# Recurrence step split by halves: hidden-state PSUM layout, per-half hand-off semaphores, order of the high-part matmuls, and a new interleaving table for the surrounding layer work

A Trainium2 kernel in raw Bass, reviewed for correctness before it was run.

## The reference

~~~python
import numpy as np
import jax
import jax.numpy as jnp
def _softmax(x, axis=-1):
    return jax.nn.softmax(x, axis=axis)
def _gelu(x):
    return jax.nn.gelu(x, approximate=True)
def _silu(x):
    return jax.nn.silu(x)
def _sigmoid(x):
    return jax.nn.sigmoid(x)
def _layernorm(x, axis=-1, eps=1e-05):
    m = jnp.mean(x, axis=axis, keepdims=True)
    v = jnp.var(x, axis=axis, keepdims=True)
    return (x - m) / jnp.sqrt(v + eps)
def _scatter_add(tgt, idx, src, axis=0):
    return tgt.at[idx].add(src)
def _segment_sum(src, seg, n):
    return jax.ops.segment_sum(src, seg, n)
kernel_name = 'mk_cond_resid_d2_seqx_r2_79a8fd'
def setup_inputs(seed: int=0):
    np.random.seed(seed)
    _w = jnp.asarray
    def _rec_inputs():
        import jax
        import jax.numpy as jnp
        _rk = jax.random.key(seed)
        x = -0.000125 + 0.9999 * jax.random.normal(jax.random.fold_in(_rk, 1), (32, 512, 512), jnp.float32)
        _lenS = 512 - jax.random.randint(jax.random.fold_in(_rk, 7), (32,), 0, max(1, 512 // 4) + 1, jnp.int32)
        _lenS2 = 512 - jax.random.randint(jax.random.fold_in(_rk, 8), (32,), 0, max(1, 512 // 4) + 1, jnp.int32)
        cond_1024 = 0.00513981 + 1.0024 * jax.random.normal(jax.random.fold_in(_rk, 11), (32, 512), jnp.float32)
        return (x, cond_1024)
    x, cond_1024 = _rec_inputs()
    def _L0_cond_setup():
        import jax, jax.numpy as jnp
        import numpy as np
        IN_FEATURES = 512
        OUT_FEATURES = 512
        BATCH = 32
        SEQ = 512
        EPS = 1e-08
        key = jax.random.key(seed)
        k1, k2, k3 = jax.random.split(key, 3)
        Efou = jax.random.normal(k1, (BATCH, SEQ, IN_FEATURES), dtype=jnp.float32)
        y = jax.random.normal(k2, (BATCH, IN_FEATURES), dtype=jnp.float32)
        weight = jax.random.normal(k3, (IN_FEATURES, OUT_FEATURES), dtype=jnp.float32)
        return {'Efou': Efou, 'y': y, 'weight': weight}
    _L0_cond_all = _L0_cond_setup()
    _L0_cond_in = {k: v for k, v in _L0_cond_all.items() if k in ('weight',)}
    del _L0_cond_all
    def _L1_cond_setup():
        import jax, jax.numpy as jnp
        import numpy as np
        import math
        N, T, D, H = (128, 256, 512, 512)
        key = jax.random.key(seed)
        k1, k2, k3, k4 = jax.random.split(key, 4)
        x = jax.random.normal(k1, (N, T, D), dtype=jnp.float32)
        h0 = jax.random.normal(k2, (N, H), dtype=jnp.float32)
        Wx = jax.random.normal(k3, (D, H), dtype=jnp.float32) / math.sqrt(D)
        Wh = jax.random.normal(k4, (H, H), dtype=jnp.float32) / math.sqrt(H)
        b = jnp.zeros((H,), dtype=jnp.float32)
        return {'x': x, 'h0': h0, 'Wx': Wx, 'Wh': Wh, 'b': b}
    _L1_cond_all = _L1_cond_setup()
    _L1_cond_in = {k: v for k, v in _L1_cond_all.items() if k in ('Wx', 'Wh', 'b')}
    del _L1_cond_all
    return {'x': x, 'cond_1024': cond_1024, 'L0_cond_weight': _L0_cond_in['weight'], 'L1_cond_Wx': _L1_cond_in['Wx'], 'L1_cond_Wh': _L1_cond_in['Wh'], 'L1_cond_b': _L1_cond_in['b']}
def reference(x, cond_1024, L0_cond_weight, L1_cond_Wx, L1_cond_Wh, L1_cond_b):
    import jax
    import jax.numpy as jnp
    def _L0_cond_ref(Efou, y, weight):
        import jax, jax.numpy as jnp
        import numpy as np
        IN_FEATURES = 512
        OUT_FEATURES = 512
        BATCH = 32
        SEQ = 512
        EPS = 1e-08
        scale = 1.0 / np.sqrt(np.float32(weight.shape[0]))
        ys = y * scale
        d = jax.lax.rsqrt(jnp.einsum('bi,io->bo', ys * ys, weight * weight) + EPS)
        out = jnp.einsum('bsi,io->bso', Efou * ys[:, None, :], weight) * d[:, None, :]
        return out
    def _L1_cond_ref(x, h0, Wx, Wh, b):
        import jax, jax.numpy as jnp
        import numpy as np
        import math
        N, T, D, H = (128, 256, 512, 512)
        xw = jnp.einsum('ntd,dh->nth', x, Wx) + b
        def step(h_prev, xw_t):
            h_next = jnp.tanh(xw_t + h_prev @ Wh)
            return (h_next, h_next)
        _, hs = jax.lax.scan(step, h0, jnp.swapaxes(xw, 0, 1))
        return jnp.swapaxes(hs, 0, 1)
    x = x + _L0_cond_ref(x, cond_1024, L0_cond_weight)
    x = x + _L1_cond_ref(x, cond_1024, L1_cond_Wx, L1_cond_Wh, L1_cond_b)
    return x
_drawn_inputs = setup_inputs
def setup_inputs(seed=0):
    import zlib
    import numpy as np
    out = dict(_drawn_inputs(seed))
    spreads = {'L1_cond_b': (0.0, 0.1)}
    factors = {}
    for name, (base, spread) in spreads.items():
        noise = np.random.default_rng([zlib.crc32(name.encode()), seed]).standard_normal(out[name].shape)
        drawn = base * np.exp(spread * noise) if base else spread * noise
        out[name] = jnp.asarray(drawn.astype(out[name].dtype))
    for name, factor in factors.items():
        out[name] = (out[name] * factor).astype(out[name].dtype)
    return out
~~~

## The kernel before

This version passed the check below.

~~~python
from contextlib import ExitStack
import concourse.bass as bass
from concourse import mybir
FP32 = mybir.dt.float32
FP32R = mybir.dt.float32r
FP16 = mybir.dt.float16
I32 = mybir.dt.int32
ALU = mybir.AluOpType
ACT = mybir.ActivationFunctionType
AX = mybir.AxisListType
P = 128
SQ = 32
EPS = 1e-8
LO = 1024.0
STEPS = 16
GROUP = 4
NG = STEPS // GROUP
STAGES = 3
def i_is(value, number):
    return isinstance(value, int) and value == number
def cond_resid_kernel(nc, x, cond, w0, wx, wh, bias, out):
    B, SEQ, F = x.shape
    FC = F // P
    NQ = P // SQ
    COLS = STEPS * B
    GCOLS = GROUP * B
    NBLK = SEQ // STEPS
    assert B == SQ and COLS == 512 and F == NQ * P and FC == NQ
    YSCALE = float(1.0 / F ** 0.5)
    HALVES = (slice(0, FC // 2), slice(FC // 2, FC))
    PAIR = 2 * GROUP
    x_blocks = x.rearrange("b (i t) (q n) -> i q b t n", t=STEPS, q=NQ)
    out_pairs = out.rearrange("b (j t) (q n) -> j q b t n", t=PAIR, q=NQ)
    with ExitStack() as ctx:
        def sb(name, shape, dt=FP32):
            return ctx.enter_context(nc.sbuf_tensor(name, shape, dt))
        def pb(name, shape=(P, 512)):
            return ctx.enter_context(nc.psum_tensor(name, list(shape), FP32))
        def sem(name):
            return ctx.enter_context(nc.semaphore(name))
        w0_raw, wx_raw, wh_raw = (sb(n, [P, FC, F]) for n in ("w0_raw", "wx_raw", "wh_raw"))
        w0_hi, w0_lo, wx_hi, wx_lo = (sb(n, [P, FC, F], FP32R) for n in ("w0_hi", "w0_lo", "wx_hi", "wx_lo"))
        wh_hi, wh_lo = (sb(n, [P, FC, F], FP16) for n in ("wh_hi", "wh_lo"))
        def raw_chunks(w, k):
            return w[:, k, :].rearrange("p (q m f) -> p m q f", q=NQ, m=FC)
        def part_chunks(w, k):
            return w[:, k, :].rearrange("p (m q f) -> p m q f", q=NQ, m=FC)
        bias_t = sb("bias_t", [P, FC])
        cond_rows = sb("cond_rows", [P, P])
        cond_t = sb("cond_t", [P, FC, B])
        ys_sq = sb("ys_sq", [P, FC, B])
        ys_cols = sb("ys_cols", [P, FC, GROUP, B])
        d_cols = sb("d_cols", [P, FC, STEPS, B])
        d_var, d_root, d_inv = (sb(n, [P, FC, B]) for n in ("d_var", "d_root", "d_inv"))
        wh_max, wh_max_all = sb("wh_max", [P, 1]), sb("wh_max_all", [P, 1])
        exps = sb("exps", [P, 3], I32)
        wh_up, wh_down, wh_down_lo = (sb(n, [P, 1]) for n in ("wh_up", "wh_down", "wh_down_lo"))
        table_warm = sb("table_warm", [P, FC])
        x_rows = sb("x_rows", [P, STEPS, FC, SQ])
        x_t = sb("x_t", [P, 2, FC, STEPS, B])
        xs = sb("xs", [P, NG, FC, GCOLS])
        xs_hi, xs_lo = (sb(n, [P, FC, COLS], FP32R) for n in ("xs_hi", "xs_lo"))
        zd = sb("zd", [P, 2, COLS])
        x1 = sb("x1", [P, 2, FC, COLS])
        x1_hi, x1_lo = (sb(n, [P, FC, COLS], FP32R) for n in ("x1_hi", "x1_lo"))
        xw = sb("xw", [P, 2, FC, COLS])
        pre_hi, pre = sb("pre_hi", [P, FC, B]), sb("pre", [P, FC, B])
        h_parts = sb("h_parts", [P, FC, 2, B], FP16)
        lo_max = sb("lo_max", [P, 1])
        y_t = sb("y_t", [P, 2, FC, GROUP, B])
        y_rows = sb("y_rows", [P, STEPS, FC, SQ])
        w_sq, wh_cols = x1[:, 0], x1[:, 1]
        rec_ps = [pb(f"rec_ps{i}", (P, FC // 2, 2, P)) for i in range(2)]
        h_ps = [pb(f"h_ps{i}", (P, FC, GROUP, B)) for i in range(2)]
        mm_ps = [pb(f"mm_ps{i}") for i in range(4)]
        setup_ps = h_ps[1]
        w0_in, wx_in, wh_in, cond_in, bias_in = (sem(n) for n in ("w0_in", "wx_in", "wh_in", "cond_in", "bias_in"))
        x_loaded = sem("x_loaded")
        stored = [sem(f"stored{k}") for k in range(2)]
        cond_ready, ys_sq_ready, w_sq_ready, d_var_ready, d_root_ready, d_ready = (
            sem(n) for n in ("cond_ready", "ys_sq_ready", "w_sq_ready", "d_var_ready", "d_root_ready", "d_ready"))
        var_done, first_done, max_ready, max_all_ready = (
            sem(n) for n in ("var_done", "first_done", "max_ready", "max_all_ready"))
        w0_hi_ready, w0_ready, wx_hi_ready, wx_ready, wh_cols_ready, wh_ready, dve_done = (
            sem(n) for n in ("w0_hi_ready", "w0_ready", "wx_hi_ready", "wx_ready", "wh_cols_ready", "wh_ready", "dve_done"))
        x_turned, xs_ready, xs_hi_ready, xs_lo_ready = (
            sem(n) for n in ("x_turned", "xs_ready", "xs_hi_ready", "xs_lo_ready"))
        z_done, zd_ready, x1_ready, x1_hi_ready, x1_lo_ready = (
            sem(n) for n in ("z_done", "zd_ready", "x1_ready", "x1_hi_ready", "x1_lo_ready"))
        xw_done, xw_ready = sem("xw_done"), sem("xw_ready")
        rec_done, pre_part, pre_ready, h_hi_ready = (
            [sem(f"{n}{i}") for i in range(2)] for n in ("rec_done", "pre_part", "pre_ready", "h_hi_ready"))
        h_ready, h_seen, h_lo_ready = sem("h_ready"), sem("h_seen"), sem("h_lo_ready")
        y_ready, y_rows_ready = sem("y_ready"), sem("y_rows_ready")
        FIRST, LOOP_FROM, LOOP_TO = -2, 2, NBLK - 2
        assert LOOP_FROM % 2 == 0 and (LOOP_TO - LOOP_FROM) % 2 == 0
        def run_blocks(engine, block_body, pairs):
            for i in range(FIRST, LOOP_FROM):
                block_body(i, i >= 0, i >= -1, True, i % 2)
            if pairs:
                with engine.Fori(0, (LOOP_TO - LOOP_FROM) // 2) as j:
                    for parity in range(2):
                        block_body(j * 2 + (LOOP_FROM + parity), True, True, True, parity)
            else:
                with engine.Fori(LOOP_FROM, LOOP_TO) as i:
                    block_body(i, True, True, True, None)
            for i in range(LOOP_TO, NBLK):
                block_body(i, True, i + 1 < NBLK, i + 2 < NBLK, i % 2)
        SUM_OUT_AT = {0: 3, 4: 0, 10: 1, 14: 2}
        TURN_OUT_AT = {1: 3, 6: 0, 13: 1, 15: 2}
        SCALE_OUT_AT = {2: 0, 5: 1, 7: 2, 9: 3}
        TURN_IN_AT = {3: 0, 8: 1, 11: 2, 12: 3}
        X1_HIGH_AT = {3: 0, 6: 1, 8: 2, 10: 3}
        XS_HIGH_AT = {8: 0, 10: 1, 13: 2, 14: 3}
        XW_OUT_AT = {12: (0,), 13: (1,), 15: (2, 3)}
        LAYER0_UNITS = [(m, half) for m in range(FC) for half in range(2)]
        LAYER1_UNITS = [(0, 0), (1, 0), (2, 0), (0, 1), (1, 1), (3, 0), (2, 1), (3, 1)]
        block = ctx.enter_context(nc.Block())
        @block.sync
        def _(sp):
            def quarter(q):
                return slice(q * SQ, (q + 1) * SQ)
            def load_weight(w_raw, w, loaded):
                rows = w.rearrange("(q c f) n -> q f c n", q=NQ, c=FC)
                for q in range(NQ):
                    sp.dma_start(w_raw[quarter(q)], rows[q]).then_inc(loaded, 16)
            def load(n):
                if not i_is(n, 0):
                    sp.wait_ge(x_turned, n * NG)
                for q in range(NQ):
                    sp.dma_start(x_rows[quarter(q)].rearrange("p t c f -> p t (c f)"), x_blocks[n, q]).then_inc(x_loaded, 16)
            def store(i, pair):
                sp.wait_ge(y_rows_ready, i * NG + 2 * pair + 2)
                for q in range(NQ):
                    sp.dma_start(out_pairs[i * 2 + pair, q],
                                 y_rows[quarter(q), pair * PAIR:(pair + 1) * PAIR].rearrange("p t c f -> p t (c f)")
                                 ).then_inc(stored[pair], 16)
            cond_quarters = cond.rearrange("b (q n) -> q b n", q=NQ)
            for q in range(NQ):
                sp.dma_start(cond_rows[quarter(q)], cond_quarters[q]).then_inc(cond_in, 16)
            load(0)
            load_weight(w0_raw, w0, w0_in)
            load_weight(wx_raw, wx, wx_in)
            load_weight(wh_raw, wh, wh_in)
            def block_body(i, load_next):
                if not i_is(i, 0):
                    store(i - 1, 1)
                if load_next:
                    load(i + 3)
                store(i, 0)
            load(1)
            load(2)
            for i in range(LOOP_FROM):
                block_body(i, True)
            with sp.Fori(LOOP_FROM, NBLK - STAGES) as i:
                block_body(i, True)
            for i in range(NBLK - STAGES, NBLK):
                block_body(i, False)
            store(NBLK - 1, 1)
            for pair in range(2):
                sp.wait_ge(stored[pair], NBLK * NQ * 16)
        @block.gpsimd
        def _(pool):
            g = nc.gpsimd
            def scale_in(n, grp, par):
                pool.wait_ge(x_turned, n * NG + grp + 1)
                g.tensor_tensor(xs[:, grp], x_t[:, par, :, grp * GROUP:(grp + 1) * GROUP, :].rearrange("p c t b -> p c (t b)"),
                                ys_cols[:].rearrange("p c t b -> p c (t b)"), ALU.mult).then_inc(xs_ready, 1)
            def xs_low(n, grp):
                pool.wait_ge(xs_hi_ready, n * NG + grp + 1)
                cols = slice(grp * GCOLS, (grp + 1) * GCOLS)
                g.tensor_tensor(xs_lo[:, :, cols], xs[:, grp], xs_hi[:, :, cols].bitcast(FP32),
                                ALU.subtract).then_inc(xs_lo_ready, 1)
            def x1_sum(n, m, par):
                pool.wait_ge(zd_ready, n * FC + m + 1)
                g.tensor_tensor(x1[:, par, m, :], zd[:, m % 2, :], x_t[:, par, m].rearrange("p t b -> p (t b)"),
                                ALU.add).then_inc(x1_ready, 1)
            def x1_low(n, m, par):
                pool.wait_ge(x1_hi_ready, n * FC + m + 1)
                g.tensor_tensor(x1_lo[:, m, :], x1[:, par, m, :], x1_hi[:, m, :].bitcast(FP32),
                                ALU.subtract).then_inc(x1_lo_ready, 1)
            def block_body(i, rec, prod, turn, par):
                if i_is(i, -1):
                    pool.wait_ge(wx_hi_ready, FC)
                    for k in range(FC):
                        g.tensor_tensor(part_chunks(wx_lo, k), raw_chunks(wx_raw, k),
                                        part_chunks(wx_hi, k).bitcast(FP32), ALU.subtract).then_inc(wx_ready, 1)
                    pool.wait_ge(max_ready, 1)
                    g.partition_all_reduce(wh_max_all[:], wh_max[:], P, bass.bass_isa.ReduceOp.max).then_inc(max_all_ready, 1)
                if prod:
                    x1_sum(i + 1, 0, 1 - par)
                if turn:
                    scale_in(i + 2, 0, par)
                if prod:
                    x1_low(i + 1, 0, 1 - par)
                    for m in (1, 2):
                        x1_sum(i + 1, m, 1 - par)
                        x1_low(i + 1, m, 1 - par)
                if turn:
                    scale_in(i + 2, 1, par)
                if prod:
                    x1_sum(i + 1, 3, 1 - par)
                    x1_low(i + 1, 3, 1 - par)
                if turn:
                    xs_low(i + 2, 0)
                    scale_in(i + 2, 2, par)
                    xs_low(i + 2, 1)
                    scale_in(i + 2, 3, par)
                    xs_low(i + 2, 2)
                    xs_low(i + 2, 3)
            pool.wait_ge(ys_sq_ready, 1)
            run_blocks(pool, block_body, True)
        @block.vector
        def _(dve):
            v = nc.vector
            done = [0]
            def link(ins):
                done[0] += 1
                ins.then_inc(dve_done, 1)
                dve.wait_ge(dve_done, done[0])
            v.memset(h_parts[:], 0.0).then_inc(h_hi_ready[0], 1)
            dve.wait_ge(cond_in, NQ * 16)
            v.transpose(cond_t[:], cond_rows[:].rearrange("p (c f) -> p c f", c=FC)).then_inc(cond_ready, 1)
            dve.wait_ge(cond_ready, 1)
            for t in range(GROUP):
                last = v.tensor_scalar(ys_cols[:, :, t, :], cond_t[:], YSCALE, None, ALU.mult)
            link(last)
            v.tensor_tensor(ys_sq[:], ys_cols[:, :, 0, :], ys_cols[:, :, 0, :], ALU.mult).then_inc(ys_sq_ready, 1)
            def setup_layer0():
                dve.wait_ge(w0_in, NQ * 16)
                for k in range(FC):
                    v.tensor_tensor(part_chunks(w_sq, k), raw_chunks(w0_raw, k), raw_chunks(w0_raw, k),
                                    ALU.mult).then_inc(w_sq_ready, 1)
                dve.wait_ge(w0_hi_ready, FC)
                for k in range(FC):
                    v.tensor_tensor(part_chunks(w0_lo, k), raw_chunks(w0_raw, k),
                                    part_chunks(w0_hi, k).bitcast(FP32), ALU.subtract).then_inc(w0_ready, 1)
                dve.wait_ge(var_done, 1)
                v.tensor_scalar(d_var[:], setup_ps[:, :, 0, :], EPS, None, ALU.add).then_inc(d_var_ready, 1)
                dve.wait_ge(d_root_ready, 1)
                link(v.reciprocal(d_inv[:], d_root[:]))
                link(v.tensor_tensor(d_var[:], d_var[:], d_inv[:], ALU.mult))
                link(v.tensor_tensor(d_var[:], d_var[:], d_inv[:], ALU.mult))
                link(v.tensor_scalar(d_var[:], d_var[:], -0.5, 1.5, ALU.mult, ALU.add))
                link(v.tensor_tensor(d_var[:], d_var[:], d_inv[:], ALU.mult))
                for t in range(STEPS):
                    v.tensor_copy(d_cols[:, :, t, :], d_var[:]).then_inc(d_ready, 1)
                dve.wait_ge(wh_in, NQ * 16)
                v.tensor_reduce(wh_max[:], wh_raw[:].rearrange("p c n -> p (c n)"), AX.X, ALU.max,
                                apply_absolute_value=True).then_inc(max_ready, 1)
                dve.wait_ge(d_ready, STEPS)
            def setup_recurrence():
                dve.wait_ge(max_all_ready, 1)
                link(v.tensor_single_scalar(exps[:, 0:1], wh_max_all[:].bitcast(I32), 23, op=ALU.logical_shift_right))
                link(v.tensor_scalar(exps[:, 0:1], exps[:, 0:1], 32.0, None, ALU.max))
                link(v.tensor_scalar(exps[:, 1:2], exps[:, 0:1], -1.0, 268.0, ALU.mult, ALU.add))
                link(v.tensor_scalar(exps[:, 2:3], exps[:, 0:1], -14.0, None, ALU.add))
                link(v.tensor_single_scalar(wh_up[:].bitcast(I32), exps[:, 1:2], 23, op=ALU.logical_shift_left))
                link(v.tensor_single_scalar(wh_down[:].bitcast(I32), exps[:, 2:3], 23, op=ALU.logical_shift_left))
                link(v.tensor_scalar(wh_down_lo[:], wh_down[:], 1.0 / LO, None, ALU.mult))
                wh_scaled = w0_raw
                dve.wait_ge(wh_cols_ready, FC)
                link(v.tensor_scalar(wh_scaled[:], wh_cols, wh_up[:], None, ALU.mult))
                link(v.tensor_copy(wh_hi[:], wh_scaled[:]))
                link(v.tensor_tensor(wh_scaled[:], wh_scaled[:], wh_hi[:], ALU.subtract))
                v.tensor_scalar(wh_lo[:], wh_scaled[:], LO, None, ALU.mult).then_inc(wh_ready, 1)
            def turn_in(n, grp, par):
                if grp == 0:
                    dve.wait_ge(x_loaded, (n + 1) * (NQ * 16))
                v.transpose(x_t[:, par, :, grp * GROUP:(grp + 1) * GROUP, :].rearrange("p c t b -> p t c b"),
                            x_rows[:, grp * GROUP:(grp + 1) * GROUP]).then_inc(x_turned, 1)
            def scale_out(n, m):
                dve.wait_ge(z_done, n * FC + m + 1)
                if not (i_is(n, 0) and m < 2):
                    dve.wait_ge(x1_ready, n * FC + m - 1)
                v.tensor_tensor(zd[:, m % 2, :], mm_ps[m][:],
                                d_cols[:, m].rearrange("p t b -> p (t b)"), ALU.mult).then_inc(zd_ready, 1)
            def sum_out(grp, par):
                v.tensor_tensor(y_t[:, grp % 2], h_ps[grp % 2][:],
                                x1[:, par, :, grp * GCOLS:(grp + 1) * GCOLS].rearrange("p c (t b) -> p c t b", t=GROUP),
                                ALU.add).then_inc(y_ready, 1)
            def turn_out(i, grp):
                dve.wait_ge(y_ready, i * NG + grp + 1)
                if grp % 2 == 0 and not i_is(i, 0):
                    dve.wait_ge(stored[grp // 2], i * (NQ * 16))
                v.transpose(y_rows[:, grp * GROUP:(grp + 1) * GROUP], y_t[:, grp % 2].rearrange("p c t b -> p t c b")).then_inc(y_rows_ready, 1)
            def pre_high(n, half, s, par):
                dve.wait_ge(rec_done[half], n + 1)
                v.scalar_tensor_tensor(out=pre_hi[:, HALVES[half]], in0=rec_ps[half][:, :, 0, 0:B], scalar=wh_down[:],
                                       in1=xw[:, par, HALVES[half], s * B:(s + 1) * B], op0=ALU.mult,
                                       op1=ALU.add).then_inc(pre_part[half], 1)
            def pre_cross(n, half):
                dve.wait_ge(pre_part[half], n + 1)
                v.scalar_tensor_tensor(out=pre[:, HALVES[half]], in0=rec_ps[half][:, :, 1, 0:B], scalar=wh_down_lo[:],
                                       in1=pre_hi[:, HALVES[half]], op0=ALU.mult,
                                       op1=ALU.add).then_inc(pre_ready[half], 1)
            def block_body(i, rec, prod, turn, par):
                if i_is(i, -1):
                    setup_layer0()
                for s in range(STEPS):
                    n = i * STEPS + s
                    if rec:
                        if s == 0:
                            dve.wait_ge(xw_ready, i * FC + FC)
                        pre_high(n, 0, s, par)
                        pre_high(n, 1, s, par)
                        pre_cross(n, 0)
                        pre_cross(n, 1)
                        if s in SUM_OUT_AT and not (i_is(i, 0) and s == 0):
                            grp = SUM_OUT_AT[s]
                            sum_out(grp, par if s else 1 - par)
                        if s in TURN_OUT_AT and not (i_is(i, 0) and s == 1):
                            grp = TURN_OUT_AT[s]
                            turn_out(i if s > 1 else i - 1, grp)
                    if prod and s in SCALE_OUT_AT:
                        scale_out(i + 1, SCALE_OUT_AT[s])
                    if turn and s in TURN_IN_AT:
                        turn_in(i + 2, TURN_IN_AT[s], par)
                    if i_is(i, -1) and s == max(SCALE_OUT_AT):
                        setup_recurrence()
                    if rec:
                        dve.wait_ge(h_ready, n + 1).then_inc(h_seen, 1)
                        v.tensor_tensor_reduce(out=h_parts[:, :, 1, :], in0=h_ps[s // GROUP % 2][:, :, s % GROUP, :],
                                               in1=h_parts[:, :, 0, :], scale=LO, scalar=0.0, op0=ALU.subtract,
                                               op1=ALU.max, accum_out=lo_max[:]).then_inc(h_lo_ready, 1)
                if i_is(i, -1):
                    dve.wait_ge(xw_ready, FC)
                    dve.wait_ge(first_done, 1)
                    link(v.tensor_tensor(xw[:, 0, :, 0:B], setup_ps[:, :, 0, :], xw[:, 0, :, 0:B], ALU.add))
            run_blocks(dve, block_body, True)
            sum_out(NG - 1, (NBLK - 1) % 2)
            turn_out(NBLK - 1, NG - 1)
        @block.scalar
        def _(act):
            a = nc.scalar
            def xs_high(n, grp):
                act.wait_ge(xs_ready, n * NG + grp + 1)
                if grp == 0 and not i_is(n, 0):
                    act.wait_ge(z_done, n * FC)
                a.activation(xs_hi[:, :, grp * GCOLS:(grp + 1) * GCOLS], xs[:, grp], ACT.Copy).then_inc(xs_hi_ready, 1)
            def x1_high(n, m, par):
                act.wait_ge(x1_ready, n * FC + m + 1)
                if m == 0 and not i_is(n, 0):
                    act.wait_ge(xw_done, n * FC)
                a.activation(x1_hi[:, m, :], x1[:, par, m, :], ACT.Copy).then_inc(x1_hi_ready, 1)
            def xw_out(n, m, par):
                act.wait_ge(xw_done, n * FC + m + 1)
                a.activation(xw[:, par, m, :], mm_ps[m][:], ACT.Identity, bias=bias_t[:, m:m + 1]).then_inc(xw_ready, 1)
            def step(n, s):
                for half in range(2):
                    act.wait_ge(pre_ready[half], n + 1)
                    a.activation(h_parts[:, HALVES[half], 0, :], pre[:, HALVES[half]], ACT.Tanh).then_inc(h_hi_ready[half], 1)
                a.activation(h_ps[s // GROUP % 2][:, :, s % GROUP, :], pre[:], ACT.Tanh).then_inc(h_ready, 1)
            def block_body(i, rec, prod, turn, par):
                if i_is(i, -1):
                    act.wait_ge(wx_in, NQ * 16)
                    for k in range(FC):
                        a.activation(part_chunks(wx_hi, k), raw_chunks(wx_raw, k), ACT.Copy).then_inc(wx_hi_ready, 1)
                    act.wait_ge(wh_in, NQ * 16)
                    for k in range(FC):
                        a.activation(part_chunks(wh_cols, k), raw_chunks(wh_raw, k), ACT.Copy).then_inc(wh_cols_ready, 1)
                for s in range(STEPS):
                    if rec:
                        step(i * STEPS + s, s)
                    if prod:
                        if s in X1_HIGH_AT:
                            x1_high(i + 1, X1_HIGH_AT[s], 1 - par)
                        for m in XW_OUT_AT.get(s, ()):
                            xw_out(i + 1, m, 1 - par)
                    if turn and s in XS_HIGH_AT:
                        xs_high(i + 2, XS_HIGH_AT[s])
                if i_is(i, -2):
                    act.wait_ge(d_var_ready, 1)
                    a.activation(d_root[:], d_var[:], ACT.Sqrt).then_inc(d_root_ready, 1)
                    act.wait_ge(bias_in, NQ * 16)
                    a.activation(table_warm[:], bias_t[:], ACT.Tanh)
            with nc.allow_non_contiguous_dma(reason="512 values of the bias, once"):
                bias_quarters = bias.rearrange("(q c f) -> q f c", q=NQ, c=FC)
                for q in range(NQ):
                    act.dma_start(bias_t[q * SQ:(q + 1) * SQ], bias_quarters[q]).then_inc(bias_in, 16)
            act.wait_ge(w0_in, NQ * 16)
            for k in range(FC):
                a.activation(part_chunks(w0_hi, k), raw_chunks(w0_raw, k), ACT.Copy).then_inc(w0_hi_ready, 1)
            run_blocks(act, block_body, True)
        @block.tensor
        def _(pe):
            mm = nc.tensor.matmul
            def cols(m):
                return slice(m * P, (m + 1) * P)
            def setup_layer0():
                pe.wait_ge(ys_sq_ready, 1)
                pe.wait_ge(w_sq_ready, FC)
                for m in range(FC):
                    for k in range(FC):
                        last = mm(setup_ps[:, m, 0, :], w_sq[:, k, cols(m)], ys_sq[:, k, :],
                                  start=(k == 0), stop=(k == FC - 1))
                last.then_inc(var_done, 1)
            def setup_recurrence():
                pe.wait_ge(wh_cols_ready, FC)
                pe.wait_ge(d_var_ready, 1)
                for m in range(FC):
                    for k in range(FC):
                        last = mm(setup_ps[:, m, 0, :], wh_cols[:, k, cols(m)], cond_t[:, k, :],
                                  start=(k == 0), stop=(k == FC - 1))
                last.then_inc(first_done, 1)
            def product(m, half, w_h, w_l, v_h, v_l, before_chunk=None):
                for k in range(FC)[HALVES[half]]:
                    if before_chunk is not None:
                        before_chunk(k)
                    mm(mm_ps[m][:], w_l[:, k, cols(m)], v_h[:, k, :], start=(k == 0), stop=False)
                    mm(mm_ps[m][:], w_h[:, k, cols(m)], v_h[:, k, :], start=False, stop=False)
                    last = mm(mm_ps[m][:], w_h[:, k, cols(m)], v_l[:, k, :], start=False, stop=(k == FC - 1))
                return last
            def layer0_unit(n, u):
                m, half = LAYER0_UNITS[u]
                if u == 0:
                    pe.wait_ge(xs_hi_ready, n * NG + NG)
                    pe.wait_ge(xs_lo_ready, n * NG + NG)
                if half == 0 and not i_is(n, 0):
                    pe.wait_ge(xw_ready, (n - 1) * FC + m + 1)
                last = product(m, half, w0_hi, w0_lo, xs_hi, xs_lo)
                if half:
                    last.then_inc(z_done, 1)
            def layer1_unit(n, u):
                m, half = LAYER1_UNITS[u]
                def x1_chunk(k):
                    pe.wait_ge(x1_hi_ready, n * FC + k + 1)
                    pe.wait_ge(x1_lo_ready, n * FC + k + 1)
                if half == 0:
                    pe.wait_ge(zd_ready, n * FC + m + 1)
                last = product(m, half, wx_hi, wx_lo, x1_hi, x1_lo, x1_chunk if m == 0 else None)
                if half:
                    last.then_inc(xw_done, 1)
            def step(i, s):
                n = i * STEPS + s
                def cross(half, ks):
                    for m in range(FC)[HALVES[half]]:
                        for k in ks:
                            mm(rec_ps[half][:, m % 2, 1, 0:B], wh_lo[:, k, cols(m)], h_parts[:, k, 0, :],
                               start=(m % 2 == 0 and k == 0), stop=False, skip_group_check=True)
                pe.wait_ge(h_hi_ready[0], n + 1)
                cross(0, (0, 1))
                if not i_is(n, 0):
                    pe.wait_ge(pre_ready[1], n)
                cross(1, (0, 1))
                if not i_is(n, 0):
                    pe.wait_ge(h_hi_ready[1], n)
                cross(0, (2, 3))
                cross(1, (2, 3))
                if not i_is(n, 0):
                    pe.wait_ge(h_lo_ready, n)
                for half in range(2):
                    for m in range(FC)[HALVES[half]]:
                        for k in range(FC):
                            last = mm(rec_ps[half][:, m % 2, :, 0:B], wh_hi[:, k, cols(m)], h_parts[:, k, :, :],
                                      start=False, stop=(m % 2 == 1 and k == FC - 1), skip_group_check=True)
                    last.then_inc(rec_done[half], 1)
            def block_body(i, rec, prod, turn, par):
                if i_is(i, -1):
                    setup_layer0()
                    pe.wait_ge(w0_ready, FC)
                if i_is(i, 0):
                    pe.wait_ge(wh_ready, 1)
                for s in range(STEPS):
                    if rec:
                        step(i, s)
                    if i_is(i, -1) and s == STEPS // 2:
                        setup_recurrence()
                        pe.wait_ge(wx_ready, FC)
                    if prod and s < STEPS // 2:
                        layer0_unit(i + 1, s)
                    if prod and s >= STEPS // 2:
                        layer1_unit(i + 1, s - STEPS // 2)
            run_blocks(pe, block_body, False)
_INS = ["x", "cond_1024", "L0_cond_weight", "L1_cond_Wx", "L1_cond_Wh", "L1_cond_b"]
def kernel(**inputs):
    import numpy as np
    import concourse.bacc as bacc
    from concourse.bass_utils import run_bass_kernel_spmd
    nc = bacc.Bacc("TRN2", target_bir_lowering=False, num_devices=1)
    arrays, args = {}, []
    for name in _INS:
        a = np.ascontiguousarray(inputs[name])
        arrays[f"in_{name}_dram"] = a
        args.append(nc.dram_tensor(f"in_{name}_dram", a.shape, mybir.dt.from_np(a.dtype), kind="ExternalInput").ap())
    shape = inputs["x"].shape
    out = nc.dram_tensor("out_dram", shape, FP32, kind="ExternalOutput").ap()
    cond_resid_kernel(nc, *args, out)
    r = run_bass_kernel_spmd(nc, [arrays], core_ids=[0])
    return r.results[0]["out_dram"]
~~~

## The change

The change shortens the serial path of each recurrence step. Tanh into PSUM, the low-part residue and the matmuls that consume it are split into two feature halves, so the tensor engine can start on chunks 0 and 1 while chunks 2 and 3 are still being finished. The two per-group `h_ps` tensors become one two-bank tensor, so that each half has its own bank and the scalar engine can write one half while the vector engine reads the other. The output sum moves to the end of each group's last step, and the slots for scaling, turning and evacuating the neighbouring blocks are retuned.

~~~diff
--- before.py
+++ after.py
@@ -65,16 +65,16 @@
         x1_hi, x1_lo = (sb(n, [P, FC, COLS], FP32R) for n in ("x1_hi", "x1_lo"))
         xw = sb("xw", [P, 2, FC, COLS])
         pre_hi, pre = sb("pre_hi", [P, FC, B]), sb("pre", [P, FC, B])
         h_parts = sb("h_parts", [P, FC, 2, B], FP16)
-        lo_max = sb("lo_max", [P, 1])
+        lo_max = sb("lo_max", [P, 2])
         y_t = sb("y_t", [P, 2, FC, GROUP, B])
         y_rows = sb("y_rows", [P, STEPS, FC, SQ])
         w_sq, wh_cols = x1[:, 0], x1[:, 1]
         rec_ps = [pb(f"rec_ps{i}", (P, FC // 2, 2, P)) for i in range(2)]
-        h_ps = [pb(f"h_ps{i}", (P, FC, GROUP, B)) for i in range(2)]
+        h_ps = pb("h_ps", (P, FC, 2 * GROUP, B))
         mm_ps = [pb(f"mm_ps{i}") for i in range(4)]
-        setup_ps = h_ps[1]
+        setup_ps = h_ps[:, :, 0, :]
         w0_in, wx_in, wh_in, cond_in, bias_in = (sem(n) for n in ("w0_in", "wx_in", "wh_in", "cond_in", "bias_in"))
         x_loaded = sem("x_loaded")
         stored = [sem(f"stored{k}") for k in range(2)]
         cond_ready, ys_sq_ready, w_sq_ready, d_var_ready, d_root_ready, d_ready = (
@@ -87,11 +87,11 @@
             sem(n) for n in ("x_turned", "xs_ready", "xs_hi_ready", "xs_lo_ready"))
         z_done, zd_ready, x1_ready, x1_hi_ready, x1_lo_ready = (
             sem(n) for n in ("z_done", "zd_ready", "x1_ready", "x1_hi_ready", "x1_lo_ready"))
         xw_done, xw_ready = sem("xw_done"), sem("xw_ready")
-        rec_done, pre_part, pre_ready, h_hi_ready = (
-            [sem(f"{n}{i}") for i in range(2)] for n in ("rec_done", "pre_part", "pre_ready", "h_hi_ready"))
-        h_ready, h_seen, h_lo_ready = sem("h_ready"), sem("h_seen"), sem("h_lo_ready")
+        rec_done, pre_part, pre_ready, h_hi_ready, h_ready, h_seen, h_lo_ready = (
+            [sem(f"{n}{i}") for i in range(2)] for n in ("rec_done", "pre_part", "pre_ready", "h_hi_ready", "h_ready",
+                                                         "h_seen", "h_lo_ready"))
         y_ready, y_rows_ready = sem("y_ready"), sem("y_rows_ready")
         FIRST, LOOP_FROM, LOOP_TO = -2, 2, NBLK - 2
         assert LOOP_FROM % 2 == 0 and (LOOP_TO - LOOP_FROM) % 2 == 0
         def run_blocks(engine, block_body, pairs):
@@ -105,15 +105,14 @@
                 with engine.Fori(LOOP_FROM, LOOP_TO) as i:
                     block_body(i, True, True, True, None)
             for i in range(LOOP_TO, NBLK):
                 block_body(i, True, i + 1 < NBLK, i + 2 < NBLK, i % 2)
-        SUM_OUT_AT = {0: 3, 4: 0, 10: 1, 14: 2}
-        TURN_OUT_AT = {1: 3, 6: 0, 13: 1, 15: 2}
-        SCALE_OUT_AT = {2: 0, 5: 1, 7: 2, 9: 3}
-        TURN_IN_AT = {3: 0, 8: 1, 11: 2, 12: 3}
-        X1_HIGH_AT = {3: 0, 6: 1, 8: 2, 10: 3}
-        XS_HIGH_AT = {8: 0, 10: 1, 13: 2, 14: 3}
-        XW_OUT_AT = {12: (0,), 13: (1,), 15: (2, 3)}
+        TURN_OUT_AT = {1: 3, 7: 0, 10: 1, 13: 2}
+        SCALE_OUT_AT = {2: 0, 4: 1, 6: 2, 8: 3}
+        TURN_IN_AT = {3: 0, 9: 1, 11: 2, 12: 3}
+        X1_HIGH_AT = {3: 0, 5: 1, 7: 2, 9: 3}
+        XS_HIGH_AT = {8: 0, 11: 1, 13: 2, 14: 3}
+        XW_OUT_AT = {12: 0, 13: 1, 14: 2, 15: 3}
         LAYER0_UNITS = [(m, half) for m in range(FC) for half in range(2)]
         LAYER1_UNITS = [(0, 0), (1, 0), (2, 0), (0, 1), (1, 1), (3, 0), (2, 1), (3, 1)]
         block = ctx.enter_context(nc.Block())
         @block.sync
@@ -195,14 +194,12 @@
                     x1_low(i + 1, 0, 1 - par)
                     for m in (1, 2):
                         x1_sum(i + 1, m, 1 - par)
                         x1_low(i + 1, m, 1 - par)
-                if turn:
-                    scale_in(i + 2, 1, par)
-                if prod:
                     x1_sum(i + 1, 3, 1 - par)
                     x1_low(i + 1, 3, 1 - par)
                 if turn:
+                    scale_in(i + 2, 1, par)
                     xs_low(i + 2, 0)
                     scale_in(i + 2, 2, par)
                     xs_low(i + 2, 1)
                     scale_in(i + 2, 3, par)
@@ -235,9 +232,9 @@
                 for k in range(FC):
                     v.tensor_tensor(part_chunks(w0_lo, k), raw_chunks(w0_raw, k),
                                     part_chunks(w0_hi, k).bitcast(FP32), ALU.subtract).then_inc(w0_ready, 1)
                 dve.wait_ge(var_done, 1)
-                v.tensor_scalar(d_var[:], setup_ps[:, :, 0, :], EPS, None, ALU.add).then_inc(d_var_ready, 1)
+                v.tensor_scalar(d_var[:], setup_ps, EPS, None, ALU.add).then_inc(d_var_ready, 1)
                 dve.wait_ge(d_root_ready, 1)
                 link(v.reciprocal(d_inv[:], d_root[:]))
                 link(v.tensor_tensor(d_var[:], d_var[:], d_inv[:], ALU.mult))
                 link(v.tensor_tensor(d_var[:], d_var[:], d_inv[:], ALU.mult))
@@ -275,9 +272,10 @@
                     dve.wait_ge(x1_ready, n * FC + m - 1)
                 v.tensor_tensor(zd[:, m % 2, :], mm_ps[m][:],
                                 d_cols[:, m].rearrange("p t b -> p (t b)"), ALU.mult).then_inc(zd_ready, 1)
             def sum_out(grp, par):
-                v.tensor_tensor(y_t[:, grp % 2], h_ps[grp % 2][:],
+                at = grp % 2 * GROUP
+                v.tensor_tensor(y_t[:, grp % 2], h_ps[:, :, at:at + GROUP, :],
                                 x1[:, par, :, grp * GCOLS:(grp + 1) * GCOLS].rearrange("p c (t b) -> p c t b", t=GROUP),
                                 ALU.add).then_inc(y_ready, 1)
             def turn_out(i, grp):
                 dve.wait_ge(y_ready, i * NG + grp + 1)
@@ -293,8 +291,14 @@
                 dve.wait_ge(pre_part[half], n + 1)
                 v.scalar_tensor_tensor(out=pre[:, HALVES[half]], in0=rec_ps[half][:, :, 1, 0:B], scalar=wh_down_lo[:],
                                        in1=pre_hi[:, HALVES[half]], op0=ALU.mult,
                                        op1=ALU.add).then_inc(pre_ready[half], 1)
+            def h_low(n, half, s):
+                dve.wait_ge(h_ready[half], n + 1).then_inc(h_seen[half], 1)
+                v.tensor_tensor_reduce(out=h_parts[:, HALVES[half], 1, :],
+                                       in0=h_ps[:, HALVES[half], s % (2 * GROUP), :],
+                                       in1=h_parts[:, HALVES[half], 0, :], scale=LO, scalar=0.0, op0=ALU.subtract,
+                                       op1=ALU.max, accum_out=lo_max[:, half:half + 1]).then_inc(h_lo_ready[half], 1)
             def block_body(i, rec, prod, turn, par):
                 if i_is(i, -1):
                     setup_layer0()
                 for s in range(STEPS):
@@ -305,11 +309,8 @@
                         pre_high(n, 0, s, par)
                         pre_high(n, 1, s, par)
                         pre_cross(n, 0)
                         pre_cross(n, 1)
-                        if s in SUM_OUT_AT and not (i_is(i, 0) and s == 0):
-                            grp = SUM_OUT_AT[s]
-                            sum_out(grp, par if s else 1 - par)
                         if s in TURN_OUT_AT and not (i_is(i, 0) and s == 1):
                             grp = TURN_OUT_AT[s]
                             turn_out(i if s > 1 else i - 1, grp)
                     if prod and s in SCALE_OUT_AT:
@@ -318,18 +319,17 @@
                         turn_in(i + 2, TURN_IN_AT[s], par)
                     if i_is(i, -1) and s == max(SCALE_OUT_AT):
                         setup_recurrence()
                     if rec:
-                        dve.wait_ge(h_ready, n + 1).then_inc(h_seen, 1)
-                        v.tensor_tensor_reduce(out=h_parts[:, :, 1, :], in0=h_ps[s // GROUP % 2][:, :, s % GROUP, :],
-                                               in1=h_parts[:, :, 0, :], scale=LO, scalar=0.0, op0=ALU.subtract,
-                                               op1=ALU.max, accum_out=lo_max[:]).then_inc(h_lo_ready, 1)
+                        for half in range(2):
+                            h_low(n, half, s)
+                        if s % GROUP == GROUP - 1:
+                            sum_out(s // GROUP, par)
                 if i_is(i, -1):
                     dve.wait_ge(xw_ready, FC)
                     dve.wait_ge(first_done, 1)
-                    link(v.tensor_tensor(xw[:, 0, :, 0:B], setup_ps[:, :, 0, :], xw[:, 0, :, 0:B], ALU.add))
+                    link(v.tensor_tensor(xw[:, 0, :, 0:B], setup_ps, xw[:, 0, :, 0:B], ALU.add))
             run_blocks(dve, block_body, True)
-            sum_out(NG - 1, (NBLK - 1) % 2)
             turn_out(NBLK - 1, NG - 1)
         @block.scalar
         def _(act):
             a = nc.scalar
@@ -349,9 +349,11 @@
             def step(n, s):
                 for half in range(2):
                     act.wait_ge(pre_ready[half], n + 1)
                     a.activation(h_parts[:, HALVES[half], 0, :], pre[:, HALVES[half]], ACT.Tanh).then_inc(h_hi_ready[half], 1)
-                a.activation(h_ps[s // GROUP % 2][:, :, s % GROUP, :], pre[:], ACT.Tanh).then_inc(h_ready, 1)
+                for half in range(2):
+                    a.activation(h_ps[:, HALVES[half], s % (2 * GROUP), :], pre[:, HALVES[half]],
+                                 ACT.Tanh).then_inc(h_ready[half], 1)
             def block_body(i, rec, prod, turn, par):
                 if i_is(i, -1):
                     act.wait_ge(wx_in, NQ * 16)
                     for k in range(FC):
@@ -364,12 +366,12 @@
                         step(i * STEPS + s, s)
                     if prod:
                         if s in X1_HIGH_AT:
                             x1_high(i + 1, X1_HIGH_AT[s], 1 - par)
-                        for m in XW_OUT_AT.get(s, ()):
-                            xw_out(i + 1, m, 1 - par)
                     if turn and s in XS_HIGH_AT:
                         xs_high(i + 2, XS_HIGH_AT[s])
+                    if prod and s in XW_OUT_AT:
+                        xw_out(i + 1, XW_OUT_AT[s], 1 - par)
                 if i_is(i, -2):
                     act.wait_ge(d_var_ready, 1)
                     a.activation(d_root[:], d_var[:], ACT.Sqrt).then_inc(d_root_ready, 1)
                     act.wait_ge(bias_in, NQ * 16)
@@ -391,17 +393,17 @@
                 pe.wait_ge(ys_sq_ready, 1)
                 pe.wait_ge(w_sq_ready, FC)
                 for m in range(FC):
                     for k in range(FC):
-                        last = mm(setup_ps[:, m, 0, :], w_sq[:, k, cols(m)], ys_sq[:, k, :],
+                        last = mm(setup_ps[:, m, :], w_sq[:, k, cols(m)], ys_sq[:, k, :],
                                   start=(k == 0), stop=(k == FC - 1))
                 last.then_inc(var_done, 1)
             def setup_recurrence():
                 pe.wait_ge(wh_cols_ready, FC)
                 pe.wait_ge(d_var_ready, 1)
                 for m in range(FC):
                     for k in range(FC):
-                        last = mm(setup_ps[:, m, 0, :], wh_cols[:, k, cols(m)], cond_t[:, k, :],
+                        last = mm(setup_ps[:, m, :], wh_cols[:, k, cols(m)], cond_t[:, k, :],
                                   start=(k == 0), stop=(k == FC - 1))
                 last.then_inc(first_done, 1)
             def product(m, half, w_h, w_l, v_h, v_l, before_chunk=None):
                 for k in range(FC)[HALVES[half]]:
@@ -446,16 +448,18 @@
                 if not i_is(n, 0):
                     pe.wait_ge(h_hi_ready[1], n)
                 cross(0, (2, 3))
                 cross(1, (2, 3))
-                if not i_is(n, 0):
-                    pe.wait_ge(h_lo_ready, n)
-                for half in range(2):
-                    for m in range(FC)[HALVES[half]]:
-                        for k in range(FC):
-                            last = mm(rec_ps[half][:, m % 2, :, 0:B], wh_hi[:, k, cols(m)], h_parts[:, k, :, :],
-                                      start=False, stop=(m % 2 == 1 and k == FC - 1), skip_group_check=True)
-                    last.then_inc(rec_done[half], 1)
+                for k_half in range(2):
+                    if not i_is(n, 0):
+                        pe.wait_ge(h_lo_ready[k_half], n)
+                    for half in range(2):
+                        for m in range(FC)[HALVES[half]]:
+                            for k in range(FC)[HALVES[k_half]]:
+                                last = mm(rec_ps[half][:, m % 2, :, 0:B], wh_hi[:, k, cols(m)], h_parts[:, k, :, :],
+                                          start=False, stop=(m % 2 == 1 and k == FC - 1), skip_group_check=True)
+                        if k_half:
+                            last.then_inc(rec_done[half], 1)
             def block_body(i, rec, prod, turn, par):
                 if i_is(i, -1):
                     setup_layer0()
                     pe.wait_ge(w0_ready, FC)
~~~

## The check

The check is the build for the chip, then a run in the instruction-level simulator with its race detector on. The run must end, and the outputs must be finite and agree with the reference within bounds. The ways it can end:

A. it passes
B. a data race: two accesses to the same memory (SBUF, PSUM or DRAM) that nothing orders, a PSUM bank conflict among them
C. a semaphore race: a wait that different increments can meet, or an increment or clear that is not ordered with a wait and can change what the wait sees
D. deadlock or hang: instructions wait on each other for ever, whether the build finds the cycle, the simulator stops, or the run times out
E. NaN or inf turns up in an output or on the way
F. wrong values: finite, but they differ from the reference by more than the check allows
G. a read of memory that was never written or still holds another tile's data, or an access out of bounds
H. the build refuses the kernel: no space, an operand or instruction that the hardware rules do not allow, or a check of the builder such as low-precision accumulation
I. the chip stops the program with an error

## The review, before the run

**PSUM layout.** `h_ps` is (128, 4, 8, 32) fp32, 4 KiB per partition. Each chunk takes 1 KiB, so chunks 0–1 fill one bank and chunks 2–3 the next. It follows two one-bank `rec_ps` tensors, so it is bank aligned. The total is 2+2+4 = 8 banks, which fits exactly.

ACT may write half 1 while DVE runs `h_low(n, 0)`, but those are different banks. `sum_out` reads both banks, and it runs only after both `dve.wait_ge(h_ready[half], n + 1)`. ACT next touches `h_ps` after `pre_ready` for step n+1, which DVE raises after `sum_out` in program order. The skill's PSUM collision rule is therefore respected. Matmul outputs `setup_ps[:, m, :]` stay inside one bank; only DVE reads span two.

**`setup_ps` now aliases slot 0, used at step 0.** DVE's last read is the linked add into `xw[:, 0, :, 0:B]`, after `first_done`. ACT's first write needs `pre_ready` from a later DVE instruction. PE's second use waits for `d_var_ready`. Safe.

**`h_parts`.**
- PE's `wh_hi` matmuls read chunks 0–1 after `h_lo_ready[0] >= n` and chunks 2–3 after `h_lo_ready[1] >= n`. Meanwhile DVE may write only chunks 2–3, part 1, so the bytes are disjoint.
- ACT overwrites part 0 after `pre_ready[0]`. `pre_cross(n, 0)` follows `pre_high(n, 1)`, which waits for `rec_done[1]`, so every PE read has ended.
- `h_ready[half]` is raised after both part-0 writes in ACT order, so `h_low` reads finished data.

**`pre`.** ACT reads it again for `h_ps`. The next `pre_cross` on either half comes after DVE has waited for that half's `h_ready`.

**Accumulation.** The bank-clearing start remains on the first `cross` matmul of each half. Main matmuls with k=0 overwrite the clear part-0 columns and add to the `cross` sums in part 1, and k=1..3 add. `rec_done[half]` is raised only when `k_half` is 1, once per step per half. The stop flag is still on the last matmul of each half.

**Output path.**
- Sums are at the ends of steps 3, 7, 11 and 15. Turns 0, 1, 2 are at 7, 10, 13, and turn 3 is at step 1 of the next block.
- Each `y_t` half is turned before reuse: sum 2 at 11 follows turn 0 at 7, sum 3 at 15 follows turn 1 at 10, and the next sum 1 follows turn 3.
- `y_ready` reaches 128 = 32·4. The last `turn_out` needs 128, so removing the trailing `sum_out` is right.
- `stored[0]` is waited on at step 7 and `stored[1]` at 13. The stores they need were issued in block i-1 and after step 1 of block i.

**`x1` reuse.** Pool rewrites `x1[:, 1-par]` after `zd_ready` from `scale_out` at step 2. The last sum of the previous block is at its step 15. Ordered.

**Deadlock with the new tables.**
- `scale_out` at 2, 4, 6, 8 needs PE units 1, 3, 5, 7, issued at steps 1, 3, 5, 7.
- `x1_high` at 3, 5, 7, 9 follows those scales through Pool.
- Pool's `x1_low(3)` needs ACT step 9. `scale_in(1)` then needs the turn at 9, and ACT consumes its result at 11.
- `xs_high` 2 and 3 need turns at 11 and 12.
- `xw_done` rises at PE steps 11, 12, 14, 15. `xw_out(2)` at ACT step 14 waits for unit 6 of PE step 14, which needs nothing from ACT after step 13's results. It is a stall, not a cycle.
- In block -1, `setup_recurrence` moves to step 8. It needs only `max_all_ready` and `wh_cols_ready`, both raised without any later DVE turn.

**Small items.** `lo_max` has a column per half. `h_seen` has no waiter, as before. Shapes are [P, 2, 32] throughout `h_low` and tanh. Each DVE op has one PSUM tensor input. Numerics change only in fp32 summation order.

**Least trusted place:** the two-bank `h_ps`, since every bank argument rests on halves landing in separate banks and on two-bank DVE reads being accepted. The skill's errata page says trn2 allows a multi-bank read.

Chances: A 91%, B 4%, C 1%, D 1%, E 0.5%, F 1%, G 0.5%, H 1%, I 0%.

Forecast: A.

## The result

The version passed the check.

## An earlier try

An earlier version of this change failed with a data race:

~~~text
PsumBankConflict: PSUM bank conflict (core 0): DVE READ(h_ps0) and the earlier Activation WRITE(h_ps0) both use PSUM bank 2, partitions 0-31, and nothing orders them: the earlier instruction is Activation instruction #38 and engine DVE is only synchronized with Activation instructions through #37. Two engines may not access one 2048-byte PSUM bank within the same 32-partition quadrant at the same time, reads included and whether or not their bytes overlap (here partitions 0-127 on Activation and 0-127 on DVE): the bank is one single-ported RAM per partition and the hardware does not arbitrate. On trn2 the NEFF runs to completion and NRT reports TRAINIUM_NC_ERROR_TYPE_PSUM_COLLISION (NRT_EXEC_COMPLETED_WITH_ERR, code 1004), a colliding read can return corrupted data and a colliding Activation or DVE write is mostly dropped; measured for every pairing of a PE write, an Activation read or write and a DVE read or write in one block, clean across quadrants and across banks. Order the two with a semaphore wait, or put them on different banks. (neuron-cc's scheduler fences such pairs, in a pass concourse does not run; Tile serializes the accesses to each PSUM bank.)
[cut]
~~~

From that version to this one:

~~~diff
--- before.py
+++ after.py
@@ -66,14 +66,14 @@
         xw = sb("xw", [P, 2, FC, COLS])
         pre_hi, pre = sb("pre_hi", [P, FC, B]), sb("pre", [P, FC, B])
         h_parts = sb("h_parts", [P, FC, 2, B], FP16)
-        lo_max = sb("lo_max", [P, 1])
+        lo_max = sb("lo_max", [P, 2])
         y_t = sb("y_t", [P, 2, FC, GROUP, B])
         y_rows = sb("y_rows", [P, STEPS, FC, SQ])
         w_sq, wh_cols = x1[:, 0], x1[:, 1]
         rec_ps = [pb(f"rec_ps{i}", (P, FC // 2, 2, P)) for i in range(2)]
-        h_ps = [pb(f"h_ps{i}", (P, FC, GROUP, B)) for i in range(2)]
+        h_ps = pb("h_ps", (P, FC, 2 * GROUP, B))
         mm_ps = [pb(f"mm_ps{i}") for i in range(4)]
-        setup_ps = h_ps[1]
+        setup_ps = h_ps[:, :, 0, :]
         w0_in, wx_in, wh_in, cond_in, bias_in = (sem(n) for n in ("w0_in", "wx_in", "wh_in", "cond_in", "bias_in"))
         x_loaded = sem("x_loaded")
         stored = [sem(f"stored{k}") for k in range(2)]
@@ -106,8 +106,7 @@
                     block_body(i, True, True, True, None)
             for i in range(LOOP_TO, NBLK):
                 block_body(i, True, i + 1 < NBLK, i + 2 < NBLK, i % 2)
-        SUM_OUT_AT = {0: 3, 5: 0, 10: 1, 14: 2}
-        TURN_OUT_AT = {1: 3, 7: 0, 13: 1, 15: 2}
+        TURN_OUT_AT = {1: 3, 7: 0, 10: 1, 13: 2}
         SCALE_OUT_AT = {2: 0, 4: 1, 6: 2, 8: 3}
         TURN_IN_AT = {3: 0, 9: 1, 11: 2, 12: 3}
         X1_HIGH_AT = {3: 0, 5: 1, 7: 2, 9: 3}
@@ -234,7 +233,7 @@
                     v.tensor_tensor(part_chunks(w0_lo, k), raw_chunks(w0_raw, k),
                                     part_chunks(w0_hi, k).bitcast(FP32), ALU.subtract).then_inc(w0_ready, 1)
                 dve.wait_ge(var_done, 1)
-                v.tensor_scalar(d_var[:], setup_ps[:, :, 0, :], EPS, None, ALU.add).then_inc(d_var_ready, 1)
+                v.tensor_scalar(d_var[:], setup_ps, EPS, None, ALU.add).then_inc(d_var_ready, 1)
                 dve.wait_ge(d_root_ready, 1)
                 link(v.reciprocal(d_inv[:], d_root[:]))
                 link(v.tensor_tensor(d_var[:], d_var[:], d_inv[:], ALU.mult))
@@ -274,7 +273,8 @@
                 v.tensor_tensor(zd[:, m % 2, :], mm_ps[m][:],
                                 d_cols[:, m].rearrange("p t b -> p (t b)"), ALU.mult).then_inc(zd_ready, 1)
             def sum_out(grp, par):
-                v.tensor_tensor(y_t[:, grp % 2], h_ps[grp % 2][:],
+                at = grp % 2 * GROUP
+                v.tensor_tensor(y_t[:, grp % 2], h_ps[:, :, at:at + GROUP, :],
                                 x1[:, par, :, grp * GCOLS:(grp + 1) * GCOLS].rearrange("p c (t b) -> p c t b", t=GROUP),
                                 ALU.add).then_inc(y_ready, 1)
             def turn_out(i, grp):
@@ -295,9 +295,9 @@
             def h_low(n, half, s):
                 dve.wait_ge(h_ready[half], n + 1).then_inc(h_seen[half], 1)
                 v.tensor_tensor_reduce(out=h_parts[:, HALVES[half], 1, :],
-                                       in0=h_ps[s // GROUP % 2][:, HALVES[half], s % GROUP, :],
+                                       in0=h_ps[:, HALVES[half], s % (2 * GROUP), :],
                                        in1=h_parts[:, HALVES[half], 0, :], scale=LO, scalar=0.0, op0=ALU.subtract,
-                                       op1=ALU.max, accum_out=lo_max[:]).then_inc(h_lo_ready[half], 1)
+                                       op1=ALU.max, accum_out=lo_max[:, half:half + 1]).then_inc(h_lo_ready[half], 1)
             def block_body(i, rec, prod, turn, par):
                 if i_is(i, -1):
                     setup_layer0()
@@ -310,9 +310,6 @@
                         pre_high(n, 1, s, par)
                         pre_cross(n, 0)
                         pre_cross(n, 1)
-                        if s in SUM_OUT_AT and not (i_is(i, 0) and s == 0):
-                            grp = SUM_OUT_AT[s]
-                            sum_out(grp, par if s else 1 - par)
                         if s in TURN_OUT_AT and not (i_is(i, 0) and s == 1):
                             grp = TURN_OUT_AT[s]
                             turn_out(i if s > 1 else i - 1, grp)
@@ -325,12 +322,13 @@
                     if rec:
                         for half in range(2):
                             h_low(n, half, s)
+                        if s % GROUP == GROUP - 1:
+                            sum_out(s // GROUP, par)
                 if i_is(i, -1):
                     dve.wait_ge(xw_ready, FC)
                     dve.wait_ge(first_done, 1)
-                    link(v.tensor_tensor(xw[:, 0, :, 0:B], setup_ps[:, :, 0, :], xw[:, 0, :, 0:B], ALU.add))
+                    link(v.tensor_tensor(xw[:, 0, :, 0:B], setup_ps, xw[:, 0, :, 0:B], ALU.add))
             run_blocks(dve, block_body, True)
-            sum_out(NG - 1, (NBLK - 1) % 2)
             turn_out(NBLK - 1, NG - 1)
         @block.scalar
         def _(act):
@@ -353,7 +351,7 @@
                     act.wait_ge(pre_ready[half], n + 1)
                     a.activation(h_parts[:, HALVES[half], 0, :], pre[:, HALVES[half]], ACT.Tanh).then_inc(h_hi_ready[half], 1)
                 for half in range(2):
-                    a.activation(h_ps[s // GROUP % 2][:, HALVES[half], s % GROUP, :], pre[:, HALVES[half]],
+                    a.activation(h_ps[:, HALVES[half], s % (2 * GROUP), :], pre[:, HALVES[half]],
                                  ACT.Tanh).then_inc(h_ready[half], 1)
             def block_body(i, rec, prod, turn, par):
                 if i_is(i, -1):
@@ -396,7 +394,7 @@
                 pe.wait_ge(w_sq_ready, FC)
                 for m in range(FC):
                     for k in range(FC):
-                        last = mm(setup_ps[:, m, 0, :], w_sq[:, k, cols(m)], ys_sq[:, k, :],
+                        last = mm(setup_ps[:, m, :], w_sq[:, k, cols(m)], ys_sq[:, k, :],
                                   start=(k == 0), stop=(k == FC - 1))
                 last.then_inc(var_done, 1)
             def setup_recurrence():
@@ -404,7 +402,7 @@
                 pe.wait_ge(d_var_ready, 1)
                 for m in range(FC):
                     for k in range(FC):
-                        last = mm(setup_ps[:, m, 0, :], wh_cols[:, k, cols(m)], cond_t[:, k, :],
+                        last = mm(setup_ps[:, m, :], wh_cols[:, k, cols(m)], cond_t[:, k, :],
                                   start=(k == 0), stop=(k == FC - 1))
                 last.then_inc(first_done, 1)
             def product(m, half, w_h, w_l, v_h, v_l, before_chunk=None):
~~~

## Which parts matter

Each of these was run through the same check:

- the change without its part at lines 395 to 457 (from `last = mm(setup_ps[:, m, 0, :], w_sq[:, k, cols(m)], ys_sq[:, k, :],`) of the kernel before: was refused by the build ("IndexError: too many indices for AP: access pattern is 3-dimensional, but 4 were indexed /   line 476, in _: run_blocks(pe, block_body, False) /   line 99, in run_blocks: block_body(i, i >= 0, i >= -1, True, i % 2)")

## Why

**Bank split of `h_ps`.** This place decides the result. In the earlier try each `h_ps[i]` had 4 chunks × 4 steps × 32 fp32 values, which is 2 KiB. Both feature halves of a step therefore shared one bank.

ACT wrote half 0, raised `h_ready[0]`, and went on to write half 1. DVE began `h_low(n, 0)` after `h_ready[0]` alone. The tool reported this pattern: a DVE read of `h_ps0` against an Activation write of `h_ps0`, both in PSUM bank 2, with DVE one Activation instruction behind (#37 against #38). The bytes need not overlap for the conflict, as the message says.

The passing version declares `h_ps = pb("h_ps", (P, FC, 2 * GROUP, B))`. One chunk takes 8 × 32 × 4 B = 1 KiB, so chunks 0–1 fill one bank and chunks 2–3 the next. ACT on half 1 and DVE on half 0 now use different banks. The total is 2 + 2 + 4 = 8 banks. With the step axis outside the chunk axis, each bank would again hold both halves of four steps, and the same conflict would be expected (not run).

**Place of `sum_out`.** The split has a price: a group sum over all chunks now reads both banks, whichever group it is. In the old mid-step place, after `pre_cross(n, 1)`, ACT is already free to write `h_ps` for step n. The sum would then collide with that write (not run).

It now follows both `h_low` calls, so DVE has waited for both `h_ready[half]` at n + 1. The next ACT write to `h_ps` needs `pre_ready` of the next step, which DVE raises after `sum_out` in its own order. The ACT work in between (`x1_high`, `xs_high`, `xw_out`) does not touch `h_ps`.

**`setup_ps`.** It is slot 0 of every chunk, which step 0 also uses. DVE's last read of it is the linked add into `xw[:, 0, :, 0:B]`. ACT's first write to `h_ps` waits for a `pre_ready` that DVE raises later.

**PE and `h_parts`.** PE waits for `h_lo_ready[k_half]` before its `wh_hi` matmuls read that half's chunks; the `cross` matmuls read only the high part, earlier. While the `wh_hi` matmuls read chunks 0–1, DVE may write only the low part of chunks 2–3. The next overwrite follows DVE's waits for both `rec_done`. Each `rec_done[half]` rises once per step because of `if k_half:`. Raising it on both passes would give two increments per step, and the wait for n + 1 would be met before the sum was complete (not run).

**Accumulation.** The only `start` per `rec_ps` bank and step stays on the first `cross` matmul of that half. Each output still adds k = 0, 1, 2, 3 in that order, and `stop` is still on the last matmul.

**Output and slot counts.** Sums fall at the ends of steps 3, 7, 11 and 15, and turns 0, 1 and 2 at steps 7, 10 and 13. Turn 3 falls at step 1 of the next block. Each `y_t` half is turned before it is refilled. With 32 blocks of four sums, `y_ready` reaches 128, which the final `turn_out` needs without a trailing sum. `xw_out` for m = 0, 1, 2, 3 sits at ACT steps 12 to 15, and its matmuls finish at PE steps 11, 12, 14 and 15. That can stall ACT but closes no cycle.

**What the runs leave open.** The earlier try differs from the passing version in the `h_ps` shape, the `setup_ps` slot, the place of the sums, the turn slots and the `lo_max` columns together, and its message is cut. Whether the second `lo_max` column was needed is not run. The run with lines 395 to 457 put back died on indexing a 3-dimensional `setup_ps`, so it says nothing about the split matmul loop.

## On a chip

The simulator's bank check matches the PSUM page of the Trainium skill, by which such a collision on trn2 completes with status 1004 and mostly wrong data for the reader. That single DVE instructions may read two PSUM banks rests on the skill's advanced-details page and on the simulator pass. No chip run is shown, and nothing shown measures whether the split shortens a step.

## The review in hindsight

The forecast was right. The step that decided it was the layout arithmetic, "Each chunk takes 1 KiB, so chunks 0–1 fill one bank and chunks 2–3 the next", followed by the question of which engine can be in which bank at once. The earlier try failed on exactly that point, so "Least trusted place: the two-bank `h_ps`" was well chosen. The review also saw that `sum_out` reads both banks, and tied it to both `h_ready` waits before it and the next `pre_ready` after it.

One statement is inaccurate: "Numerics change only in fp32 summation order." For any one output element the matmuls still arrive as k = 0, 1, 2, 3 after the cross terms. Only the interleaving between different outputs changes, and the halved tanh is elementwise. Reading the `k_half` loop for a fixed `half` and `m` shows this.

## What to carry to other kernels

When a PSUM tile is split into pieces that two engines hand over separately, compute the byte range of each piece and check that the pieces fall in different 2 KiB banks; disjoint bytes in one bank and 32-partition quadrant still conflict when nothing orders the accesses. Then look again at every reader that spans all the pieces, because it now touches several banks and must sit where no other engine can be reading or writing any of them. If a semaphore is split with the data, check that each half is still raised exactly once per step.
